# A change to a kernel

A Trainium2 kernel in raw Bass. Each change is traced through the code before it is run; then its result is given, and at the end why.

## The inputs

The reference program's inputs, by name, type and shape:

~~~text
x: float32 [16, 64, 512]
ctx_4096: float32 [16, 128, 512]
L0_xattn_Wq: float32 [512, 4096]
L0_xattn_Wk: float32 [512, 512]
L0_xattn_Wv: float32 [512, 512]
L0_xattn_Wo: float32 [4096, 512]
L0_attn_wq: float32 [512, 512]
L0_attn_wk: float32 [512, 512]
L0_attn_wv: float32 [512, 512]
L0_attn_wo: float32 [512, 512]
L0_ffn_router_weight: float32 [64, 512]
L0_ffn_router_bias: float32 [64]
L0_ffn_expert_bias: float32 [64, 512]
~~~

## The kernel

This version passes the check below. Parts that the changes do not touch are left out, as marked.

~~~python
from contextlib import ExitStack
import concourse.bass as bass
from concourse import mybir
import numpy as np
F32 = mybir.dt.float32
F32R = mybir.dt.float32r
ALU = mybir.AluOpType
ACT = mybir.ActivationFunctionType
AX = mybir.AxisListType
P = 128
D = 512
KT = D // P
B, NL, NC = 16, 64, 128
NK = NL + NC
TT = B * NL // P
# ... lines 16 to 18 left out
E = 64
# ... lines 20 to 22 left out
def wait_pos(eng, sem, value):
    if isinstance(value, int) and value <= 0:
        return
    eng.wait_ge(sem, value)
def wait_apart(eng, sem, value):
    if not isinstance(value, int):
# ... lines 29 to 35 left out
def load_wq(sp, env, c, i):
    wait_pos(sp, env["wq_low"], c - 1)
    row = (c // (2 * G)) * G + c % G
    sp.dma_start(env["wq_f"][:, i], env["wq"][bass.ds(row, 1)].rearrange("r p (k d) -> p (r k) d", k=KT))\
# ... lines 40 to 44 left out
def low_wq(dve, env, c, i):
    dve.wait_ge(env["wq_high"], c + 1)
    dve.tensor_tensor(env["wq_split"][1][:, i], env["wq_f"][:, i], env["wq_split"][0][:, i].bitcast(F32),
                      ALU.subtract).then_inc(env["wq_low"], 1)
def next_stage_views(env):
    xnT, q_all, wq_f, wq_split = env["xnT"], env["q_all"], env["wq_f"], env["wq_split"]
    env["c_w_f"] = [q_all[:, 0, i * KT:(i + 1) * KT, :] for i in range(2)]
    env["c_w"] = {name: [xnT[n][:, :, i * D:(i + 1) * D] for i in range(2)] for n, name in enumerate("kq")}
    env["c_rows"] = [q_all[:, 1, i, :] for i in range(G)]
    env["c_xn"], env["d_xn"] = (wq_f[:, i].rearrange("p k n -> p (k n)") for i in range(2))
    env["c_xT"], env["d_xT"] = ([w[:, i] for w in wq_split] for i in range(2))
# ... lines 56 to 61 left out
def c_low_slice(dve, env, n, k):
    high, low = (w[:, k, :] for w in env["c_w"]["kq"[n]])
    dve.wait_ge(env["c_w_high"], KT * n + k + 1)
    dve.tensor_tensor(low, env["c_w_f"][n][:, k, :], high.bitcast(F32), ALU.subtract).then_inc(env["c_w_low"], 1)
def c_weights_split(n):
    return KT * min(n + 1, 2) + max(n - 1, 0)
def c_tile(env, t):
    return env["x1"][:, bass.ds(t, 1), :].rearrange("p t d -> p (t d)")
# ... lines 70 to 74 left out
def c_inverse_deviation(pool, env, t):
    wait_apart(pool, env["c_stats_ready"], 2 * t + 2)
    pool.tensor_scalar(env["c_var"][:], env["c_mv"][:, 1:2], EPS, None, ALU.add).then_inc(env["c_var_ready"], 1)
# ... lines 78 to 80 left out
def c_normalised(dve, env, t):
    dve.wait_ge(env["c_rstd_ready"], t + 1)
    wait_pos(dve, env["c_xT_ps"], t)
    dve.tensor_scalar(env["c_xn"], c_tile(env, t), env["c_mv"][:, 0:1], env["c_rstd"][:], ALU.subtract, ALU.mult)\
        .then_inc(env["c_xn_ready"], 1)
def c_x_turned(pe, env, t, bank):
    pe.wait_ge(env["c_xn_ready"], t + 1)
    for k in range(KT):
        last = pe.transpose(bank[:, k * P:(k + 1) * P], env["c_xn"][:, k * P:(k + 1) * P], env["ident"][:])
    last.then_inc(env["c_xT_ps"], 1)
def c_high_x(act, env, t, bank):
    act.wait_ge(env["c_xT_ps"], t + 1)
    wait_pos(act, env["vp_ps"], t)
    act.activation(env["c_xT"][0].rearrange("p k n -> p (k n)"), bank[:], ACT.Copy).then_inc(env["c_xT_high"], 1)
def c_low_x(dve, env, t, bank):
    high, low = (a.rearrange("p k n -> p (k n)") for a in env["c_xT"])
    dve.wait_ge(env["c_xT_high"], t + 1)
    dve.tensor_tensor(low, bank[:], high.bitcast(F32), ALU.subtract).then_inc(env["c_xT_low"], 1)
def stage_keys_values(nc, env):
    ctx = ExitStack()
    with ctx:
        def sb(name, shape, dt=F32):
            return ctx.enter_context(nc.sbuf_tensor(name, shape, dt))
        def ps(name):
            return ctx.enter_context(nc.psum_tensor(name, [P, 512], F32))
        def sem(name):
            return ctx.enter_context(nc.semaphore(name))
        x1, xnT, ident = env["x1"], env["xnT"], env["ident"]
        wk_f = sb("wk_f", [P, KT, D])
        wv_f = sb("wv_f", [P, KT, D])
        wk = [sb(f"wk_{n}", [P, KT, D], F32R) for n in "hl"]
        wv = [sb(f"wv_{n}", [P, KT, D], F32R) for n in "hl"]
        ctx_f = [sb(f"ctx_f{i}", [P, KT, 2, NC]) for i in range(2)]
        seq = [[sb(f"seq{i}_{n}", [P, KT, 2 * NK], F32R) for n in "hl"] for i in range(2)]
# ... lines 115 to 119 left out
        xn = sb("a_xn", [P, 2, D])
# ... lines 121 to 125 left out
        ps_t = ps("a_ps_t")
        ps_k = [ps(f"a_ps_k{i}") for i in range(2)]
        ps_v = [ps(f"a_ps_v{i}") for i in range(3)]
# ... lines 129 to 151 left out
        def _(sp):
            def load(t, i):
                wait_pos(sp, xn_ready, t - 1)
                sp.dma_start(x1[:, bass.ds(t, 1), :], env["x"][bass.ds(t, 1)].rearrange("t p d -> p t d"))\
                    .then_inc(x_in[i], 16)
                wait_pos(sp, ctx_low, t - 1)
                sp.dma_start(ctx_f[i][:], env["ctxT"][bass.ds(t, 1)].rearrange("t p c -> p (t c)")
                             .rearrange("p (k b n) -> p k b n", k=KT, b=2)).then_inc(ctx_in[i], 16)
            def store(t, i):
                wait_apart(sp, k_out, HK * (t + 1))
                sp.wait_ge(v_out, 3 * (t + 1))
                sp.dma_start(env["kv_dram"][bass.ds(t, 1)].rearrange("t p c -> p (t c)"),
# ... lines 164 to 179 left out
        def _(pool):
            pool.memset(ident[:], 0.0).then_inc(ident_ready, 1)
            pool.wait_ge(ident_ready, 1)
            pool.affine_select(out=ident[:], in_=ident[:], compare_op=ALU.not_equal, fill=1.0, base=0,
                               pattern=[[-1, P]], channel_multiplier=1).then_inc(ident_ready, 1)
            pool.memset(minus_half[:], -0.5).then_inc(ident_ready, 1)
            def inverse_deviation(t, i):
                wait_apart(pool, ln_steps, 2 * t + 2)
                pool.tensor_scalar(var[:, i, :], mv[:, i, 1:2], EPS, None, ALU.add).then_inc(var_ready, 1)
                pool.wait_ge(var_ready, t + 1)
                pool.tensor_tensor(rstd[:, i, :], var[:, i, :], minus_half[:], ALU.pow).then_inc(rstd_ready, 1)
            def keep_latents(t, i):
                pool.wait_ge(lat_low, t + 1)
                for n in range(2):
                    last = pool.tensor_copy(xnT[n][:, :, bass.ds(t * P, P)], latents(seq[i][n]).bitcast(F32))
# ... lines 195 to 205 left out
        def _(act):
# ... lines 207 to 211 left out
            def split_latents(tb, i):
# ... lines 213 to 215 left out
                act.activation(latents(seq[i][0]), ps_t[:].rearrange("p (k n) -> p k n", k=KT),
# ... lines 217 to 225 left out
            for n, (f, _, _) in enumerate(weight_parts):
# ... lines 227 to 246 left out
        def _(dve):
            def layernorm(tb, i):
# ... lines 249 to 251 left out
                xt = x1[:, bass.ds(t, 1), :].rearrange("p t d -> p (t d)")
# ... lines 253 to 256 left out
                dve.tensor_scalar(xn[:, i, :], xt, mv[:, i, 0:1], rstd[:, i, :], ALU.subtract, ALU.mult)\
                    .then_inc(xn_ready, 1)
            def split_ctx(tb, i):
                t = 2 * tb + i
                dve.wait_ge(ctx_high, t + 1)
                dve.tensor_tensor(contexts(seq[i][1]), ctx_f[i][:], contexts(seq[i][0]).bitcast(F32),
                                  ALU.subtract).then_inc(ctx_low, 1)
            def split_latents(tb, i):
                t = 2 * tb + i
                dve.wait_ge(lat_high, t + 1)
                dve.tensor_tensor(latents(seq[i][1]), ps_t[:].rearrange("p (k n) -> p k n", k=KT),
                                  latents(seq[i][0]).bitcast(F32), ALU.subtract).then_inc(lat_low, 1)
# ... lines 269 to 276 left out
            for n, (f, _, _) in enumerate(weight_parts):
                high, low = split_parts[n]
                dve.wait_ge(w_high, n + 1)
                dve.tensor_tensor(low, f, high.bitcast(F32), ALU.subtract).then_inc(w_low, 1)
# ... lines 281 to 298 left out
        def _(pe):
            def transposes(t, i):
                pe.wait_ge(xn_ready, t + 1)
                wait_pos(pe, lat_low, t)
                for k in range(KT):
                    last = pe.transpose(ps_t[:, k * P:(k + 1) * P], xn[:, i, k * P:(k + 1) * P], ident[:])
# ... lines 305 to 349 left out
def stage_cross_attention(nc, env):
    ctx = ExitStack()
    with ctx:
        def sb(name, shape, dt=F32):
            return ctx.enter_context(nc.sbuf_tensor(name, shape, dt))
        def ps(name):
            return ctx.enter_context(nc.psum_tensor(name, [P, 512], F32))
        def sem(name):
            return ctx.enter_context(nc.semaphore(name))
# ... lines 359 to 364 left out
        x1, xnT, ident = env["x1"], env["xnT"], env["ident"]
        wq = env["wq_split"]
        wo_f = sb("wo_f", [P, 2, D])
        wo = [sb(f"wo_{n}", [P, WO_RING, D], F32R) for n in "hl"]
        kv_f = sb("kv_f", [P, 2, KV])
        kv = [sb(f"kv_{n}", [P, 2, KV], F32R) for n in "hl"]
        q_all = env["q_all"]
        q = [sb(f"q_{n}", [P, 2, G, NL], F32R) for n in "hl"]
        probs = [sb(f"probs{i}", [P, NL + 4 * NK]) for i in range(2)]
        pT_ctx = [sb(f"pT_ctx_{n}", [P, 512], F32R) for n in "hl"]
        pT_lat = [sb(f"pT_lat_{n}", [P, 512], F32R) for n in "hl"]
        oT = [sb(f"oT_{n}", [P, 2, G, P], F32R) for n in "hl"]
# ... lines 377 to 379 left out
        ps_q = [ps(f"ps_q{i}") for i in range(2)]
        ps_s = [ps(f"ps_s{i}") for i in range(2)]
        ps_tc, ps_tl, ps_o, ps_y = ps("ps_tc"), ps("ps_tl"), ps("ps_o"), ps("ps_y")
# ... lines 383 to 403 left out
        def _(sp):
            def load_kv(pair, i):
                wait_pos(sp, kv_low, pair - 1)
                t, h = pair % TT, pair // TT
                sp.dma_start(kv_f[:, i, :], env["kv_dram"][bass.ds(t, 1), :, bass.ds(h * KV, KV)]
# ... lines 409 to 428 left out
        def _(pool):
            def load_wo(w, i):
                wait_pos(pool, wo_low, w - 1)
                pool.dma_start(wo_f[:, i, :], env["wo"][bass.ds(w * HD, HD), :]).then_inc(wo_in[i], 16)
            def split_wo(w, i):
# ... lines 434 to 436 left out
                place = bass.ds(w % WO_RING, 1)
                pool.tensor_copy(wo[0][:, place, :], wo_f[:, i:i + 1, :]).then_inc(wo_high, 1)
                wait_apart(pool, wo_high, w + 1)
                pool.tensor_tensor(wo[1][:, place, :], wo_f[:, i:i + 1, :], wo[0][:, place, :].bitcast(F32),
                                   ALU.subtract).then_inc(wo_low, 1)
# ... lines 442 to 453 left out
        def step_queries(bi, k):
            return q_all[:, bass.ds((bi // 2) % 2, 1), :, bass.ds((bi % 2) * 4 * NL + k * NL, NL)]\
# ... lines 456 to 460 left out
        def tail_slice(bi, k):
            return 4 * bi + k - (STEPS - 2 * KT + 1) if isinstance(bi, int) else -1
        @block.scalar
        def _(act):
            def queries_out(c, i, parity, g):
                act.wait_ge(q_ps, c + 1)
                act.activation(q_all[:, bass.ds(parity, 1), bass.ds(g, 1), :].rearrange("p a g t -> p (a g t)"),
# ... lines 468 to 536 left out
        def _(dve):
            def low_kv(pair, i):
                dve.wait_ge(kv_high, pair + 1)
                dve.tensor_tensor(kv[1][:, i, :], kv_f[:, i, :], kv[0][:, i, :].bitcast(F32), ALU.subtract)\
                    .then_inc(kv_low, 1)
            def low_q(bi, k):
                dve.wait_ge(q_high, 4 * bi + k + 1)
                dve.tensor_tensor(q[1][:, k % 2], step_queries(bi, k), q[0][:, k % 2].bitcast(F32), ALU.subtract)\
# ... lines 545 to 552 left out
            def normalise(bi, k):
# ... lines 554 to 557 left out
                for j in range(4):
                    p = probs[i][:, NL + j * NK:NL + (j + 1) * NK]
                    last = dve.tensor_scalar(p, p, rsum[:, i, j:j + 1], None, ALU.mult)
                last.then_inc(probs_ready, 1)
            def low_probs(bi, k):
                n, rows = 4 * bi + k, slice(k % 2 * NL, k % 2 * NL + NL)
                dve.wait_ge(pT_high, 2 * n + 1)
                dve.tensor_tensor(pT_ctx[1][:], ps_tc[:], pT_ctx[0][:].bitcast(F32), ALU.subtract).then_inc(pT_low, 1)
                dve.wait_ge(pT_high, 2 * n + 2)
                dve.tensor_tensor(pT_lat[1][rows, :], ps_tl[rows, :], pT_lat[0][rows, :].bitcast(F32), ALU.subtract)\
                    .then_inc(pT_low, 1)
            def add_output(pair):
                dve.wait_ge(y_head, (pair + 1) * G)
                xt = x1[:, bass.ds(pair % TT, 1), :].rearrange("p t d -> p (t d)")
                dve.tensor_tensor(xt, ps_y[:], xt, ALU.add).then_inc(x_added, 1)
            def low_out(bi, k):
                dve.wait_ge(oT_high, 4 * bi + k + 1)
                cols = slice(k % 2 * NL, (k % 2 + 1) * NL)
                dve.tensor_tensor(oT[1][:, k // 2, :, cols], ps_o[:].rearrange("p (g t) -> p g t", g=G),
                                  oT[0][:, k // 2, :, cols].bitcast(F32), ALU.subtract).then_inc(oT_low, 1)
            def body(bi, wqs=4, first=False, last=False):
                for k in range(4):
                    row_max(bi, k)
                    if k % 2 and not first:
                        add_output(2 * bi + k // 2 - 2)
# ... lines 583 to 613 left out
            add_output(STEPS // 2 - 2)
            c_low_x(dve, env, 0, ps_q[0])
            c_low_slice(dve, env, 1, KT - 1)
            add_output(STEPS // 2 - 1)
        @block.tensor
        def _(pe):
# ... lines 620 to 623 left out
            def queries(c, i, half):
                pe.wait_ge(wq_low, c + 1)
                wait_pos(pe, q_out, c - 1)
                product(ps_q[i][:], [(wq[a][:, i, t, :], xnT[b][:, t, bass.ds(half * HT, HT)])
# ... lines 628 to 642 left out
            def transposes(bi, k):
# ... lines 644 to 646 left out
                for j in range(4):
                    start = NL + j * NK + (NL if s else 0)
                    last = pe.transpose(ps_tc[:, j * P:(j + 1) * P], probs[s][:, start:start + NC], ident[:])
                last.then_inc(pT_ps, 1)
                for j in range(4):
                    if s:
                        last = pe.transpose(ps_tl[:, j * P:(j + 1) * P], probs[s][:, j * NK:j * NK + P], ident[:])
                    else:
                        start = NL + j * NK + NC
                        last = pe.transpose(ps_tl[0:NL, j * P:(j + 1) * P], probs[s][:, start:start + NL], ident[:])
                last.then_inc(pT_ps, 1)
            def output_product(pair, i, heads):
                if 0 in heads:
                    pe.wait_ge(oT_low, 2 * (pair + 1))
                    wait_pos(pe, x_added, pair)
                for g in heads:
                    w = pair // TT * G + g
                    pe.wait_ge(wo_low, w + 1)
                    for n, (a, b) in enumerate(PASSES):
                        last = pe.matmul(ps_y[:], oT[a][:, i, g, :], wo[b][:, bass.ds(w % WO_RING, 1), :]
                                         .rearrange("p w d -> p (w d)"), start=(g == 0 and n == 0),
                                         stop=(g == G - 1 and n == 2))
                    last.then_inc(y_head, 1)
# ... lines 670 to 682 left out
            def body(bi, next_queries=True, first=False, last=False):
                for k in range(4):
# ... lines 685 to 687 left out
                    if not (first and k < 3):
                        output_product(pair, i, range(head, head + 3))
                    transposes(bi, k)
                    if not (first and k < 3):
                        output_product(pair, i, range(head + 3, head + 4))
# ... lines 693 to 705 left out
            output_product(STEPS // 2 - 2, 0, range(G // 2, G))
            output_product(STEPS // 2 - 1, 1, range(G))
def stage_self_attention_and_experts(nc, env):
    ctx = ExitStack()
    with ctx:
        def sb(name, shape, dt=F32):
            return ctx.enter_context(nc.sbuf_tensor(name, shape, dt))
        def ps(name):
            return ctx.enter_context(nc.psum_tensor(name, [P, 512], F32))
        def sem(name):
            return ctx.enter_context(nc.semaphore(name))
        x1, ident, minus_half = env["x1"], env["ident"], env["minus_half"]
# ... lines 718 to 720 left out
        w = dict(env["c_w"], **{n: [sb(f"c_w{n}_{p}", [P, KT, D], F32R) for p in "hl"] for n in "vo"})
        ident_r = sb("ident_r", [P, P], F32R)
        cmask_f, cmask = sb("c_mask_f", [P, D]), sb("c_mask", [P, D], F32R)
        bmask = sb("c_bmask", [P, 4])
        cos, sin = sb("c_cos", [P, SD]), sb("c_sin", [P, SD])
        xT = env["c_xT"]
        rows = iter(env["c_rows"])
        rot_a, rot_b = ({n: next(rows) for n in "kq"} for _ in range(2))
        kT = [sb(f"c_kT_{p}", [P, 4, P], F32R) for p in "hl"]
        qz = [[sb(f"qz{i}_{p}", [P, 4, 2, P], F32R) for p in "hl"] for i in range(2)]
        kblk = [[sb(f"kblk{s}_{p}", [P, 4, 4, NL], F32R) for p in "hl"] for s in range(2)]
        v_f, v_swap = next(rows), next(rows)
        vz = [[sb(f"vz{i}_{p}", [P, 2, D], F32R) for p in "hl"] for i in range(2)]
        probs = [next(rows) for _ in range(2)]
        nmax, psum_p, rsum = (sb(n, [P, 2, 8]) for n in ("c_nmax", "c_psum", "c_rsum"))
        pT = [sb(f"c_pT_{p}", [P, 4, P], F32R) for p in "hl"]
        oT = [sb(f"c_oT_{p}", [P, 2, 4, P], F32R) for p in "hl"]
        ps_t = ps("c_ps_t")
        ps_p = [ps(f"c_ps_p{i}") for i in range(2)]
        ps_s = [ps(f"c_ps_s{i}") for i in range(2)]
        ps_pt = ps("c_ps_pt")
        ps_o = ps("c_ps_o")
        rw = [sb(f"rw_{p}", [P, KT, E], F32R) for p in "hl"]
        eb = [sb(f"eb_{p}", [E, D], F32R) for p in "hl"]
# ... lines 745 to 757 stand in the diff
        tables = sem("c_tables")
        qz_zeroed, vz_zeroed = sem("qz_zeroed"), [sem("vz_zeroed0"), sem("vz_zeroed1")]
        xT_low = env["c_xT_low"]
        kp_ps, qp_ps, vp_ps = sem("kp_ps"), sem("qp_ps"), env["vp_ps"]
        k_turned, q_turned = sem("k_turned"), sem("q_turned")
        k_rot, q_rot = sem("k_rot"), sem("q_rot")
        kT_ps, kT_high, kT_low = sem("c_kT_ps"), sem("c_kT_high"), sem("c_kT_low")
        qT_ps, qz_high, qz_low = sem("c_qT_ps"), sem("c_qz_high"), sem("c_qz_low")
        kblk_ready = sem("kblk_ready")
        v_out = sem("v_out_c")
        v_swapped = sem("v_swapped")
        vz_high, vz_low = sem("vz_high"), sem("vz_low")
        vz_even = sem("vz_even")
        s_ps, max_ready = sem("c_s_ps"), sem("c_max_ready")
        exp_done, rsum_ready = sem("c_exp_done"), sem("c_rsum_ready")
        probs_ready = sem("c_probs_ready")
        pT_ps, pT_high, pT_low = sem("c_pT_ps"), sem("c_pT_high"), sem("c_pT_low")
        o_ps, oT_high, oT_low = sem("c_o_ps"), sem("c_oT_high"), sem("c_oT_low")
        y_ps, x_added = sem("c_y_ps"), sem("c_x_added")
        d_stored = sem("d_stored")
        d_stats_ready = sem("d_stats_ready")
        d_var_ready, d_rstd_ready = sem("d_var_ready"), sem("d_rstd_ready")
        d_xn_ready = sem("d_xn_ready")
        d_xT_ps, d_xT_high, d_xT_low = sem("d_xT_ps"), sem("d_xT_high"), sem("d_xT_low")
        l_ps = sem("l_ps")
        steps = sem("d_steps")
        d_exp_done = sem("d_exp_done")
        chosen_ready = sem("chosen_ready")
        wT_ps, wT_high, wT_low = sem("wT_ps"), sem("wT_high"), sem("wT_low")
        d_y_ps, y_part, y_ready = sem("d_y_ps"), sem("y_part"), sem("y_ready")
        block = ctx.enter_context(nc.Block())
        def tile(t):
            return x1[:, bass.ds(t, 1), :].rearrange("p t d -> p (t d)")
        def is_last(t):
            return isinstance(t, int) and t == TT - 1
        def has_two_after(t):
            return not isinstance(t, int) or t < TT - 2
        def run(eng, slot):
            def two_tiles(tb):
                for i in range(2):
                    for o in range(4):
                        slot(2 * tb + i, i, o)
            two_tiles(0)
            with eng.Fori(1, TT // 2 - 1) as tb:
                two_tiles(tb)
# ... lines 803 to 808 stand in the diff
            rows = slice(h * NL, (h + 1) * NL)
            src = (v_f if j == h else v_swap)[rows, :]
            def heads(a):
                return a.rearrange("p (g h d) -> p g h d", h=2, d=SD)[:, :, h, :]
            return [heads(vz[i][p][rows, j, :]) for p in range(2)], heads(src)
        def own_columns(a):
            return a[:].rearrange("p o j (c n) -> p o (j c) n", c=2)[:, :, 0:4:3, :]
        def batches(a):
            return a[:].rearrange("p (o j n) -> p o j n", o=4, j=2)
        def output_block(o, q):
            rows = slice(32 * q, 32 * q + 32)
            return rows, ps_o[rows, :].rearrange("p (j q n) -> p j q n", j=2, q=4)[:, :, q, :]
        @block.sync
        def _(sp):
            for i, (dst, src) in enumerate(((cos, "cos"), (sin, "sin"), (bmask, "bmask"), (cmask_f, "cmask"))):
                if i == 3:
                    c_load_w(sp, env, 2)
                sp.dma_start(dst[:], env[src]).then_inc(table_in[i], 16)
            c_load_w(sp, env, 3)
            sp.dma_start(rbias[:], env["router_bias"].unsqueeze(0).broadcast_to([P, E])).then_inc(table_in[4], 16)
            def swap(t):
                sp.wait_ge(v_out, t + 1)
                wait_pos(sp, vz_low, t)
                for h in range(2):
                    sp.dma_start(v_swap[h * NL:(h + 1) * NL, :], v_f[(1 - h) * NL:(2 - h) * NL, :])\
# ... lines 834 to 840 stand in the diff
            sp.dma_start(w_f[0][:, :, 0:E], env["router_wT"].rearrange("(k p) e -> p k e", p=P)).then_inc(w_in[4], 16)
            sp.wait_ge(w_low, c_weights_split(3))
            sp.dma_start(w_f[1][0:E, 0, :], env["expert_bias"]).then_inc(w_in[5], 16)
            swap(2)
            with sp.Fori(3, TT) as t:
                swap(t)
                store(t - 3)
            for t in range(TT - 3, TT):
                store(t)
            sp.wait_ge(d_stored, 16 * TT)
        @block.gpsimd
        def _(pool):
            def d_inverse_deviation(t):
                wait_apart(pool, d_stats_ready, 2 * t + 2)
                pool.tensor_scalar(d_var[:], d_mv[:, 1:2], EPS, None, ALU.add).then_inc(d_var_ready, 1)
                pool.wait_ge(d_var_ready, t + 1)
                pool.tensor_tensor(d_rstd[:], d_var[:], minus_half[:], ALU.pow).then_inc(d_rstd_ready, 1)
            def rotate(t, n, turned, rot):
                pool.wait_ge(turned, t + 1)
                pool.tensor_tensor(rot_a[n][:], rot_a[n][:], rot_b[n][:], ALU.add).then_inc(rot, 1)
            def spread_keys(t, s):
                pool.wait_ge(kT_low, t + 1)
                wait_pos(pool, s_ps, 2 * (2 * t + s - 1))
                for p in range(2):
                    k = kT[p][:, 2 * s:2 * s + 2, :].rearrange("p a (j n) -> p (a j) n", j=2).bitcast(F32)
                    last = pool.tensor_tensor(kblk[s][p][:], k.unsqueeze(2).broadcast_to([P, 4, 4, NL]),
                                              bmask[:].unsqueeze(1).unsqueeze(3).broadcast_to([P, 4, 4, NL]), ALU.mult)
                last.then_inc(kblk_ready, 1)
            def low_values(t, i):
                pool.wait_ge(vz_high, t + 1)
                for h in range(2):
# ... lines 872 to 874 left out
                    for j in range(2):
                        dst, src = value_block(i, j, h)
                        last = pool.tensor_tensor(dst[1], src, dst[0].bitcast(F32), ALU.subtract)
# ... lines 878 to 893 left out
            def slot(t, i, o):
                if o == 0 and has_experts(t):
                    d_inverse_deviation(t - 2)
                if is_last(t):
# ... lines 898 to 913 left out
        def _(act):
            def copy(out, in_):
                return act.activation(out, in_, ACT.Copy)
            def split_w(n):
                act.wait_ge(w_in[n], 16)
                copy(w[names[n]][0][:], w_f[n % 2]).then_inc(w_high, 1)
            def high_k(t):
                act.wait_ge(kT_ps, t + 1)
                wait_pos(act, kblk_ready, 2 * t)
                copy(kT[0][:].rearrange("p k n -> p (k n)"), ps_t[:]).then_inc(kT_high, 1)
            def high_q(t, i):
                act.wait_ge(qT_ps, t + 1)
                wait_pos(act, s_ps, 4 * (t - 1))
                act.activation(own_columns(qz[i][0]), batches(ps_t), ACT.Copy, scale=SCALE).then_inc(qz_high, 1)
            def values_out(t):
                act.wait_ge(vp_ps, t + 1)
                wait_pos(act, vz_low, t)
                copy(v_f[:], ps_p[0][:]).then_inc(v_out, 1)
            def high_values(t, i):
                act.wait_ge(v_swapped, 32 * (t + 1))
                if isinstance(t, int) and t < 2:
                    act.wait_ge(vz_zeroed[i], 1)
                wait_pos(act, o_ps, 4 * (t - 1))
                for j in range(2):
                    for h in range(2):
                        dst, src = value_block(i, j, h)
                        last = copy(dst[0], src)
# ... lines 941 to 949 left out
            def high_probs(m):
                act.wait_ge(pT_ps, m + 1)
                wait_pos(act, o_ps, m)
                copy(pT[0][:].rearrange("p k n -> p (k n)"), ps_pt[:]).then_inc(pT_high, 1)
            def high_out(t, i, o):
                m = 4 * t + o
                act.wait_ge(o_ps, m + 1)
                if o == 0:
                    wait_pos(act, y_ps, t - 1)
                for q in range(4):
                    rows, src = output_block(o, q)
# ... lines 961 to 977 stand in the diff
            copy(ident_r[:], ident[:]).then_inc(tables, 1)
            split_w(2)
            act.wait_ge(qz_zeroed, 1)
            high_q(0, 0)
            c_high_x(act, env, 1, ps_t)
            values_out(0)
            exponential(0, 0)
            high_values(0, 0)
            exponential(1, 1)
            def slot(t, i, o):
                m = 4 * t + o
                more = not is_last(t)
                high_probs(m)
                if o == 1 and has_experts(t):
# ... lines 992 to 997 stand in the diff
                    high_values(t + 1, 1 - i)
                if not (isinstance(m, int) and m == 0):
                    high_out(*before(t, i, o))
                if o == 1 and more:
                    high_q(t + 1, 1 - i)
                if o == 2 and has_two_after(t):
                    c_high_x(act, env, t + 2, ps_t)
                if o == 2 and has_experts(t):
                    d_exponential(t - 2)
                if more or o < 2:
                    exponential(m + 2, o % 2)
                if o == 0 and more:
                    high_k(t + 1)
                if isinstance(m, int) and m == 2:
                    split_w(3)
                if isinstance(m, int) and m == 5:
                    act.wait_ge(w_in[4], 16)
                    copy(rw[0][:], w_f[0][:, :, 0:E]).then_inc(w_high, 1)
                    act.wait_ge(w_in[5], 16)
# ... lines 1017 to 1026 stand in the diff
                return dve.tensor_tensor(out, a, b.bitcast(F32), ALU.subtract)
            def low_w(n):
                dve.wait_ge(w_high, c_weights_split(n))
                sub(w[names[n]][1][:], w_f[n % 2], w[names[n]][0][:]).then_inc(w_low, 1)
            def flat(a):
                return a[:].rearrange("p k n -> p (k n)")
            def turn(t, n, proj, bank, turned, rot_T):
                dve.wait_ge(proj, t + 1)
                wait_pos(dve, rot_T, t)
                heads = "p (h d) -> p h d"
                dve.tensor_tensor(rot_a[n][:].rearrange(heads, d=SD), bank[:].rearrange(heads, d=SD),
                                  cos[:].unsqueeze(1).broadcast_to([P, D // SD, SD]), ALU.mult)
                pairs = "p (h c e) -> p h c e"
                for e in range(2):
                    last = dve.tensor_tensor(
                        rot_b[n][:].rearrange(pairs, c=SD // 2, e=2)[:, :, :, e],
                        bank[:].rearrange(pairs, c=SD // 2, e=2)[:, :, :, 1 - e],
                        sin[:].rearrange("p (c e) -> p c e", e=2)[:, :, e].unsqueeze(1)
                        .broadcast_to([P, D // SD, SD // 2]), ALU.mult)
                last.then_inc(turned, 1)
            def low_k(t):
                dve.wait_ge(kT_high, t + 1)
                sub(flat(kT[1]), ps_t[:], flat(kT[0])).then_inc(kT_low, 1)
            def low_q(t, i):
                dve.wait_ge(qz_high, t + 1)
                for o in range(4):
                    last = dve.scalar_tensor_tensor(own_columns(qz[i][1])[:, o], batches(ps_t)[:, o], SCALE,
                                                    own_columns(qz[i][0])[:, o].bitcast(F32), ALU.mult, ALU.subtract)
# ... lines 1055 to 1062 left out
            def divide_by_sum(m, b):
# ... lines 1064 to 1066 left out
                dve.tensor_tensor(heads(probs[b]), heads(probs[b]), per_head(rsum, b), ALU.mult)\
                    .then_inc(probs_ready, 1)
            def low_probs(m):
                dve.wait_ge(pT_high, m + 1)
                sub(flat(pT[1]), ps_pt[:], flat(pT[0])).then_inc(pT_low, 1)
            def low_out(t, i, o):
                m = 4 * t + o
                dve.wait_ge(oT_high, m + 1)
                for q in range(4):
                    rows, src = output_block(o, q)
                    dst = [oT[p][rows, i, o, :].rearrange("p (j n) -> p j n", j=2) for p in range(2)]
                    last = sub(dst[1], src, dst[0])
                last.then_inc(oT_low, 1)
            def add_output(t):
                dve.wait_ge(y_ps, t + 1)
                dve.tensor_tensor(tile(t), ps_p[1][:], tile(t), ALU.add).then_inc(x_added, 1)
            def d_statistics(t):
                wait_apart(dve, x_added, t + 1)
                dve.bn_stats(d_stats[:], tile(t)).then_inc(d_stats_ready, 1)
                wait_apart(dve, d_stats_ready, 2 * t + 1)
# ... lines 1087 to 1100 stand in the diff
                def step(n, instruction):
                    instruction.then_inc(steps, 1)
                    wait_apart(dve, steps, 7 * t + n)
                dve.wait_ge(d_exp_done, t + 1)
                step(3, dve.reciprocal(d_rsum[:], d_psum[:]))
# ... lines 1106 to 1122 stand in the diff
                dve.wait_ge(table_in[i], 16)
            turn(0, "k", kp_ps, ps_p[0], k_turned, kT_ps)
            dve.memset(vz[0][0][:].bitcast(F32), 0.0)
            turn(0, "q", qp_ps, ps_p[1], q_turned, qT_ps)
            dve.memset(vz[0][1][:].bitcast(F32), 0.0).then_inc(vz_zeroed[0], 1)
            low_k(0)
            low_w(2)
            dve.wait_ge(qz_zeroed, 1)
            low_q(0, 0)
            c_low_x(dve, env, 1, ps_t)
            row_max(0, 0)
            row_max(1, 1)
            divide_by_sum(0, 0)
            turn(1, "k", kp_ps, ps_p[0], k_turned, kT_ps)
            def slot(t, i, o):
                m = 4 * t + o
                more = not is_last(t)
                if o == 1 and more:
                    low_k(t + 1)
                if more or o < 3:
                    divide_by_sum(m + 1, (o + 1) % 2)
                low_probs(m)
                if has_experts(t):
                    if o == 0:
                        d_normalised(t - 2)
                    if o == 1:
                        d_low_x(t - 2)
                    if o == 2:
                        d_logits(t - 2)
                    if o == 3:
# ... lines 1153 to 1159 stand in the diff
                if o == 0 and has_two_after(t):
                    c_statistics(dve, env, t + 2)
                if o == 0 and more:
                    turn(t + 1, "q", qp_ps, ps_p[1], q_turned, qT_ps)
                if o == 1 and more:
                    low_q(t + 1, 1 - i)
                if o == 1 and has_two_after(t):
                    c_normalised(dve, env, t + 2)
                if o == 2 and has_two_after(t):
                    c_low_x(dve, env, t + 2, ps_t)
                if o == 2 and has_experts(t):
# ... lines 1171 to 1178 stand in the diff
                    low_w(3)
                if isinstance(m, int) and m == 5:
                    dve.wait_ge(w_high, c_weights_split(4))
                    sub(rw[1][:], w_f[0][:, :, 0:E], rw[0][:]).then_inc(w_low, 1)
                    dve.wait_ge(w_high, c_weights_split(5))
                    sub(eb[1][:], w_f[1][0:E, 0, :], eb[0][:]).then_inc(w_low, 1)
# ... lines 1185 to 1200 stand in the diff
                for k in range(KT):
                    last = pe.transpose(ps_t[:, k * P:(k + 1) * P], src[:, k * P:(k + 1) * P], ident[:])
                last.then_inc(done, 1)
            def project(n, bank, done):
                ops = [(a, b, k) for a, b in PASSES for k in range(KT)]
                for c, (a, b, k) in enumerate(ops):
                    last = pe.matmul(bank[:], xT[a][:, k, :], w[n][b][:, k, :], start=(c == 0),
                                     stop=(c == len(ops) - 1))
                last.then_inc(done, 1)
            def x_turned(t):
                wait_pos(pe, qz_low, t)
                c_x_turned(pe, env, t, ps_t)
# ... lines 1213 to 1222 left out
            def k_turn(t):
                pe.wait_ge(k_rot, t + 1)
                pe.wait_ge(xT_low, t + 1)
                turn_tile(rot_a["k"], kT_ps)
            def q_turn(t):
                pe.wait_ge(q_rot, t + 1)
                pe.wait_ge(kT_low, t + 1)
                turn_tile(rot_a["q"], qT_ps)
# ... lines 1231 to 1245 left out
            def probs_turned(m, b):
                pe.wait_ge(probs_ready, m + 1)
                wait_pos(pe, pT_low, m)
                for q in range(4):
                    last = pe.transpose(ps_pt[:, q * P:(q + 1) * P], probs[b][:, q * P:(q + 1) * P], ident[:])
# ... lines 1251 to 1258 left out
                    for c, (a, b) in enumerate(PASSES):
                        last = pe.matmul(ps_o[:, j * 256:(j + 1) * 256], vz[i][a][:, j, o * P:(o + 1) * P],
                                         pT[b][:, :, j * NL:(j + 1) * NL], start=(c == 0), stop=(c == 2))
                last.then_inc(o_ps, 1)
            def output_product(t, i):
                pe.wait_ge(oT_low, 4 * (t + 1))
                if isinstance(t, int) and t + 3 > TT:
                    pe.wait_ge(x_added, t)
                else:
                    pe.wait_ge(q_turned, t + 3)
                for c, (a, b, k) in enumerate([(a, b, k) for a, b in PASSES for k in range(4)]):
# ... lines 1270 to 1292 stand in the diff
            q_project(0)
            k_turn(0)
            q_turn(0)
            x_turned(1)
            pe.wait_ge(w_low, c_weights_split(2))
            v_project(0)
            pe.wait_ge(tables, 1)
            scores(0, 0, 0)
            scores(0, 0, 1)
            k_project(1)
            def slot(t, i, o):
                more = not is_last(t)
                if o >= 2 and isinstance(t, int) and t == 1:
                    pe.wait_ge(w_low, c_weights_split(3 if o == 2 else 5))
                probs_turned(4 * t + o, o % 2)
                if o == 3 and has_experts(t):
                    d_w_turned(t - 2)
                if o < 2:
                    scores(t, i, o + 2)
                elif more:
                    scores(t + 1, 1 - i, o - 2)
                if o == 0 and more:
                    q_project(t + 1)
                    k_turn(t + 1)
                if o == 1 and more:
                    q_turn(t + 1)
                    v_project(t + 1)
# ... lines 1320 to 1329 stand in the diff
                    d_x_turned(t - 2)
                if o == 1 and has_experts(t):
                    router(t - 2)
# ... lines 1333 to 1343 stand in the diff
            return ctx.enter_context(nc.sbuf_tensor(name, shape, dt))
        def sem(name):
            return ctx.enter_context(nc.semaphore(name))
        env["ident"] = sb("ident", [P, P])
        env["minus_half"] = sb("minus_half", [P, 1])
        env["x1"] = sb("x1", [P, TT, D])
        env["kv_stored"] = [sem(f"kv_stored{i}") for i in range(2)]
        env["wq_in"] = [sem(f"wq_in{i}") for i in range(2)]
        env["wq_high"], env["wq_low"] = sem("wq_high"), sem("wq_low")
        env["q_ps"] = sem("q_ps")
        env["xnT"] = [sb(f"xnT_{n}", [P, KT, TT * P], F32R) for n in "hl"]
        env["wq_f"] = sb("wq_f", [P, 2, KT, HD])
        env["wq_split"] = [sb(f"wq_{n}", [P, 2, KT, HD], F32R) for n in "hl"]
# ... lines 1357 to 1371 left out
def kernel(**inputs):
# ... lines 1373 to 1375 left out
    order = np.arange(D).reshape(2, 2, 2, 4, SD).transpose(0, 2, 1, 3, 4).reshape(-1)
    half = np.arange(P) % NL
    angle = np.outer(half, 1.0 / 10000.0 ** (np.arange(0, SD, 2).astype(np.float32) / SD)).astype(np.float32)
    arrays = dict(
        x=a["x"].reshape(TT, P, D),
# ... lines 1381 to 1393 left out
    env = {n: nc.dram_tensor(f"in_{n}", v.shape, mybir.dt.from_np(v.dtype), kind="ExternalInput").ap()
           for n, v in arrays.items()}
    env["kv_dram"] = nc.dram_tensor("kv_dram", (TT, P, HK * KV), F32, kind="Internal").ap()
    env["out"] = nc.dram_tensor("out", (TT, P, D), F32, kind="ExternalOutput").ap()
    build(nc, **env)
    r = run_bass_kernel_spmd(nc, [{f"in_{n}": v for n, v in arrays.items()}], core_ids=[0])
    return r.results[0]["out"].reshape(B, NL, D)
~~~

## The check

Each version is built for the chip and then run in the instruction-level simulator with its race detector on. The run must end, and the outputs must be finite and agree with the reference within bounds. A version can fail by a data race, a semaphore race, a deadlock, NaN or inf, wrong values, a read of memory that it has not written, or a refusal by the build. The simulator fills memory that was never written with NaN and refuses most reads of bytes that still belong to an earlier tile. The race detector takes semaphore waits and drains, with what follows from them, as order. Queue order serves between TensorE's matmuls and transposes, except in the row-tile case below; on another engine it does not order a compute instruction's write after an earlier compute instruction's read, whatever the distance. It also counts as data races, when nothing orders them, two engines on one PSUM bank and 32-partition quadrant, reads included; two matmuls from different row tiles of one tiling mode into one bank and quadrant; and two Pool instructions in which different Q7 cores both read or both write the same 16 partitions, the cores being counted from each operand's start partition. A wait on an engine's compute instruction covers its earlier compute instructions. Most reads of SBUF or PSUM bytes last written under another tensor's name are refused, padding included.

## Change 1, to the kernel above

~~~diff
--- before.py
+++ after.py
@@ -745,13 +745,12 @@
         rbias = sb("rbias", [P, E])
         d_stats, d_mv = sb("d_stats", [P, 6]), sb("d_mv", [P, 2])
         d_var, d_rstd = sb("d_var", [P, 1]), sb("d_rstd", [P, 1])
-        d_xn, d_xT = env["d_xn"], env["d_xT"]
         logits, d_probs, rest, chosen = (sb(n, [P, E]) for n in ("logits", "d_probs", "rest", "chosen"))
         d_nmax, d_psum, d_rsum, wsum = (sb(n, [P, 1]) for n in ("d_nmax", "d_psum", "d_rsum", "wsum"))
         top = sb("top", [P, 8])
-        wT = [sb(f"wT_{p}", [E, P], F32R) for p in "hl"]
-        y = sb("y", [P, D])
-        ps_d = ps("ps_d")
+        wT = [[sb(f"wT{i}_{p}", [E, P], F32R) for p in "hl"] for i in range(2)]
+        d_own = dict(xn=env["d_xn"], xT=env["d_xT"], wT=wT[0], y=sb("y", [P, D])[:], bank=ps("ps_d"))
+        d_spare = dict(xn=env["c_xn"], xT=env["c_xT"], wT=wT[1], y=rot_a["k"], bank=ps_t)
         w_in = env["c_w_in"]
         table_in = [sem(f"c_table_in{i}") for i in range(5)]
         w_high, w_low = env["c_w_high"], env["c_w_low"]
@@ -803,6 +802,12 @@
             two_tiles(TT // 2 - 1)
         def has_experts(t):
             return not isinstance(t, int) or t >= 2
+        def experts_buffers(t):
+            return d_spare if isinstance(t, int) and t == TT - 2 else d_own
+        def used_before(t):
+            if not isinstance(t, int) or t < TT - 2:
+                return t
+            return 0 if t == TT - 2 else TT - 2
         def before(t, i, o):
             return (t, i, o - 1) if o else (t - 1, 1 - i, 3)
         def value_block(i, j, h):
@@ -834,7 +839,8 @@
                         .then_inc(v_swapped, 16)
             def store(t):
                 sp.wait_ge(y_ready, t + 1)
-                sp.dma_start(env["out"][bass.ds(t, 1)].rearrange("t p d -> p (t d)"), y[:]).then_inc(d_stored, 16)
+                sp.dma_start(env["out"][bass.ds(t, 1)].rearrange("t p d -> p (t d)"), experts_buffers(t)["y"])\
+                    .then_inc(d_stored, 16)
             swap(0)
             swap(1)
             sp.wait_ge(w_low, c_weights_split(2))
@@ -961,17 +967,19 @@
                     last = copy(oT[0][rows, i, o, :].rearrange("p (j n) -> p j n", j=2), src)
                 last.then_inc(oT_high, 1)
             def d_high_x(t):
+                d = experts_buffers(t)
                 act.wait_ge(d_xT_ps, t + 1)
-                wait_pos(act, l_ps, t)
-                copy(d_xT[0].rearrange("p k n -> p (k n)"), ps_d[:]).then_inc(d_xT_high, 1)
+                wait_pos(act, l_ps, used_before(t))
+                copy(d["xT"][0].rearrange("p k n -> p (k n)"), d["bank"][:]).then_inc(d_xT_high, 1)
             def d_exponential(t):
                 act.wait_ge(steps, 7 * t + 2)
                 act.activation(d_probs[:], logits[:], ACT.Exp, bias=d_nmax[:], accum_out=d_psum[:])\
                     .then_inc(d_exp_done, 1)
             def d_high_w(t):
+                d = experts_buffers(t)
                 act.wait_ge(wT_ps, t + 1)
-                wait_pos(act, d_y_ps, t)
-                copy(wT[0][:], ps_d[0:E, 0:P]).then_inc(wT_high, 1)
+                wait_pos(act, d_y_ps, used_before(t))
+                copy(d["wT"][0][:], d["bank"][0:E, 0:P]).then_inc(wT_high, 1)
             high_k(0)
             act.wait_ge(table_in[3], 16)
             copy(cmask[:], cmask_f[:])
@@ -992,6 +1000,8 @@
                     d_high_x(t - 2)
                 if o == 3 and has_experts(t):
                     d_high_w(t - 2)
+                if o == 3 and is_last(t):
+                    d_high_x(t - 1)
                 if o == 2 and more:
                     values_out(t + 1)
                 if o == 3 and more:
@@ -1017,10 +1027,11 @@
                     copy(eb[0][:], w_f[1][0:E, 0, :]).then_inc(w_high, 1)
             run(act, slot)
             high_out(TT - 1, 1, 3)
-            for t in range(TT - 2, TT):
-                d_high_x(t)
-                d_exponential(t)
-                d_high_w(t)
+            d_exponential(TT - 2)
+            d_high_w(TT - 2)
+            d_high_x(TT - 1)
+            d_exponential(TT - 1)
+            d_high_w(TT - 1)
         @block.vector
         def _(dve):
             def sub(out, a, b):
@@ -1087,14 +1098,16 @@
                 dve.bn_aggr(d_mv[:], d_stats[:]).then_inc(d_stats_ready, 1)
             def d_normalised(t):
                 dve.wait_ge(d_rstd_ready, t + 1)
-                dve.tensor_scalar(d_xn, tile(t), d_mv[:, 0:1], d_rstd[:], ALU.subtract, ALU.mult)\
+                dve.tensor_scalar(experts_buffers(t)["xn"], tile(t), d_mv[:, 0:1], d_rstd[:], ALU.subtract, ALU.mult)\
                     .then_inc(d_xn_ready, 1)
             def d_low_x(t):
+                d = experts_buffers(t)
                 dve.wait_ge(d_xT_high, t + 1)
-                sub(d_xT[1].rearrange("p k n -> p (k n)"), ps_d[:], d_xT[0].rearrange("p k n -> p (k n)")).then_inc(d_xT_low, 1)
+                sub(d["xT"][1].rearrange("p k n -> p (k n)"), d["bank"][:], d["xT"][0].rearrange("p k n -> p (k n)"))\
+                   .then_inc(d_xT_low, 1)
             def d_logits(t):
                 dve.wait_ge(l_ps, t + 1)
-                dve.tensor_tensor(logits[:], ps_d[:, 0:E], rbias[:], ALU.add).then_inc(steps, 1)
+                dve.tensor_tensor(logits[:], experts_buffers(t)["bank"][:, 0:E], rbias[:], ALU.add).then_inc(steps, 1)
                 dve.wait_ge(steps, 7 * t + 1)
                 dve.tensor_reduce(d_nmax[:], logits[:], AX.X, ALU.max, negate=True).then_inc(steps, 1)
             def d_choose(t):
@@ -1106,17 +1119,21 @@
                 step(4, dve.tensor_scalar(d_probs[:], d_probs[:], d_rsum[:], None, ALU.mult))
                 step(5, dve.max(top[:], d_probs[:]))
                 step(6, dve.match_replace(rest[:], top[:], d_probs[:], 0.0))
+                wait_pos(dve, wT_ps, t)
                 dve.tensor_tensor(chosen[:], d_probs[:], rest[:], ALU.subtract).then_inc(chosen_ready, 1)
                 step(7, dve.tensor_reduce(wsum[:], top[:], AX.X, ALU.add))
-                wait_pos(dve, d_stored, 16 * t)
-                dve.scalar_tensor_tensor(y[:], d_xn, wsum[:], tile(t), ALU.mult, ALU.add).then_inc(y_part, 1)
+                d = experts_buffers(t)
+                wait_pos(dve, d_stored, 16 * used_before(t))
+                dve.scalar_tensor_tensor(d["y"], d["xn"], wsum[:], tile(t), ALU.mult, ALU.add).then_inc(y_part, 1)
             def d_low_w(t):
+                d = experts_buffers(t)
                 dve.wait_ge(wT_high, t + 1)
-                sub(wT[1][:], ps_d[0:E, 0:P], wT[0][:]).then_inc(wT_low, 1)
+                sub(d["wT"][1][:], d["bank"][0:E, 0:P], d["wT"][0][:]).then_inc(wT_low, 1)
             def d_add(t):
+                d = experts_buffers(t)
                 dve.wait_ge(d_y_ps, t + 1)
                 dve.wait_ge(y_part, t + 1)
-                dve.tensor_tensor(y[:], y[:], ps_d[:], ALU.add).then_inc(y_ready, 1)
+                dve.tensor_tensor(d["y"], d["y"], d["bank"][:], ALU.add).then_inc(y_ready, 1)
             c_statistics(dve, env, 1)
             c_normalised(dve, env, 1)
             for i in range(2):
@@ -1153,7 +1170,7 @@
                         d_low_w(t - 2)
                 if not (isinstance(m, int) and m == 0):
                     low_out(*before(t, i, o))
-                if o == 3 and not (isinstance(t, int) and t == 0):
+                if o == (1 if is_last(t) else 3) and not (isinstance(t, int) and t == 0):
                     add_output(t - 1)
                 if more or o < 2:
                     row_max(m + 2, o % 2)
@@ -1171,8 +1188,12 @@
                     d_choose(t - 2)
                 if o == 3 and has_experts(t):
                     d_add(t - 2)
-                if o == 3 and not (isinstance(t, int) and t == 0):
+                if o == (1 if is_last(t) else 3) and not (isinstance(t, int) and t == 0):
                     d_statistics(t - 1)
+                if o == 2 and is_last(t):
+                    d_normalised(t - 1)
+                if o == 3 and is_last(t):
+                    d_low_x(t - 1)
                 if o == 3 and has_two_after(t):
                     turn(t + 2, "k", kp_ps, ps_p[0], k_turned, kT_ps)
                 if isinstance(m, int) and m == 2:
@@ -1185,16 +1206,18 @@
                     dve.wait_ge(table_in[4], 16)
             run(dve, slot)
             low_out(TT - 1, 1, 3)
-            for t in range(TT - 2, TT):
-                if t == TT - 1:
-                    add_output(t)
-                    d_statistics(t)
-                d_normalised(t)
-                d_low_x(t)
-                d_logits(t)
-                d_choose(t)
-                d_low_w(t)
-                d_add(t)
+            d_logits(TT - 2)
+            d_choose(TT - 2)
+            add_output(TT - 1)
+            d_statistics(TT - 1)
+            d_low_w(TT - 2)
+            d_normalised(TT - 1)
+            d_add(TT - 2)
+            d_low_x(TT - 1)
+            d_logits(TT - 1)
+            d_choose(TT - 1)
+            d_low_w(TT - 1)
+            d_add(TT - 1)
         @block.tensor
         def _(pe):
             def turn_tile(src, done):
@@ -1270,23 +1293,27 @@
                     last = pe.matmul(ps_p[1][:], oT[a][:, i, k, :], w["o"][b][:, k, :], start=(c == 0), stop=(c == 11))
                 last.then_inc(y_ps, 1)
             def d_x_turned(t):
+                d = experts_buffers(t)
                 pe.wait_ge(d_xn_ready, t + 1)
-                wait_pos(pe, y_ready, t)
+                wait_pos(pe, y_ready, used_before(t))
                 for k in range(KT):
-                    last = pe.transpose(ps_d[:, k * P:(k + 1) * P], d_xn[:, k * P:(k + 1) * P], ident[:])
+                    last = pe.transpose(d["bank"][:, k * P:(k + 1) * P], d["xn"][:, k * P:(k + 1) * P], ident[:])
                 last.then_inc(d_xT_ps, 1)
             def router(t):
+                d = experts_buffers(t)
                 pe.wait_ge(d_xT_low, t + 1)
                 for c, (a, b, k) in enumerate([(a, b, k) for a, b in PASSES for k in range(KT)]):
-                    last = pe.matmul(ps_d[:, 0:E], d_xT[a][:, k, :], rw[b][:, k, :], start=(c == 0), stop=(c == 11))
+                    last = pe.matmul(d["bank"][:, 0:E], d["xT"][a][:, k, :], rw[b][:, k, :], start=(c == 0),
+                                     stop=(c == 11))
                 last.then_inc(l_ps, 1)
             def d_w_turned(t):
                 wait_apart(pe, chosen_ready, t + 1)
-                pe.transpose(ps_d[0:E, 0:P], chosen[:], ident[:]).then_inc(wT_ps, 1)
+                pe.transpose(experts_buffers(t)["bank"][0:E, 0:P], chosen[:], ident[:]).then_inc(wT_ps, 1)
             def d_output(t):
+                d = experts_buffers(t)
                 pe.wait_ge(wT_low, t + 1)
                 for c, (a, b) in enumerate(PASSES):
-                    last = pe.matmul(ps_d[:], wT[a][:], eb[b][:], start=(c == 0), stop=(c == 2))
+                    last = pe.matmul(d["bank"][:], d["wT"][a][:], eb[b][:], start=(c == 0), stop=(c == 2))
                 last.then_inc(d_y_ps, 1)
             pe.wait_ge(w_low, c_weights_split(1))
             k_project(0)
@@ -1320,10 +1347,16 @@
                 if o == 2:
                     if has_two_after(t):
                         x_turned(t + 2)
-                    if not (isinstance(t, int) and t == 0):
+                    if not (isinstance(t, int) and t == 0 or is_last(t)):
                         output_product(t - 1, 1 - i)
+                if o == 0 and is_last(t):
+                    output_product(t - 1, 1 - i)
                 if o == 3 and has_experts(t):
                     d_output(t - 2)
+                if o == 2 and is_last(t):
+                    d_x_turned(t - 1)
+                if o == 3 and is_last(t):
+                    router(t - 1)
                 if o == 3 and has_two_after(t):
                     k_project(t + 2)
                 if o == 0 and has_experts(t):
@@ -1333,11 +1366,12 @@
                 outputs(t, i, o)
             run(pe, slot)
             output_product(TT - 1, 1)
-            for t in range(TT - 2, TT):
-                d_x_turned(t)
-                router(t)
-                d_w_turned(t)
-                d_output(t)
+            d_w_turned(TT - 2)
+            d_x_turned(TT - 1)
+            d_output(TT - 2)
+            router(TT - 1)
+            d_w_turned(TT - 1)
+            d_output(TT - 1)
 def build(nc, **env):
     with ExitStack() as ctx:
         def sb(name, shape, dt=F32):
~~~

### Trace

1. Hunks in order, with TT = 16*64/128 = 8, so tiles 6 and 7 are the special ones.
 - Setup: `wT` doubled. `d_own` holds env d_xn, d_xT, `wT[0]`, `y`, `ps_d`. `d_spare` holds c_xn, c_xT, `wT[1]`, `rot_a["k"]`, `ps_t`.
 - Helpers `experts_buffers` (tile 6 gets spare) and `used_before` (6 gives 0, 7 gives 6, otherwise t).
 - SP: `store` picks y by tile.
 - ACT: `d_high_x`, `d_high_w` by tile; `d_high_x(6)` in slot 7, o=3; new tail.
 - DVE: experts functions by tile; new `wT_ps` wait in `d_choose`; `d_stored` wait becomes `16 * used_before(t)`; add_output(6) and d_statistics(6) at slot 7, o=1; d_normalised(6) at o=2; d_low_x(6) at o=3; new tail.
 - PE: functions by tile; output_product(6) at slot 7, o=0; d_x_turned(6) at o=2; router(6) at o=3; new tail.

2. Loop arguments. `run` does tiles 0 and 1, then Fori 1..2 (tiles 2 to 5), then tiles 6 and 7 as Python integers. Experts calls with t-2 reach 0..3 in the loop, then 4 and 5: all own. SP's Fori stores 0..4, and 5, 6, 7 are integers. The integer tests therefore select spare only for tile 6.

3. Is ps_t free for d_x_turned(6)? Its earlier uses end with q_turn(7), high_q(7) and low_q(7) in slot 6, o=1. `d_x_turned` waits d_xn_ready >= 7, and d_normalised(6) is issued later on DVE than low_q(7), which waited qz_high 8. That covers both readers.

4. The c_xn and c_xT bytes. c_xn was last read by c_x_turned(7); c_low_x(7) on DVE waited c_xT_high, which followed c_xT_ps. c_xT was last read by v_project(7) on PE in slot 6; d_high_x(6) waits d_xT_ps >= 7, from a later PE instruction. The missing l_ps wait costs nothing.

5. rot_a["k"] as y of tile 6. Its last reader is k_turn(7), whose kT_ps leads through high_k(7) to low_k(7) on DVE, before d_choose(6). It is a full-width row AP, 512 fp32, matching the bank. The spare `wT` is written by ACT and DVE before d_output(6). These operands are legal SBUF or PSUM ones for their engines.

6. Could the early output product deadlock? output_product(6) waits oT_low >= 28 and x_added >= 6. m=27 has outputs in slot 6, o=3; high_out(6,0,3) and low_out(6,0,3) stand in slot 7, o=0, and before them DVE needs only probs_turned(28), which PE issued at the start of the slot. add_output(5) was in slot 6, o=3. add_output(6) at slot 7, o=1 gives x_added 7, as output_product(7) needs. No cycle.

7. Statistics moved early. d_statistics(6) overwrites d_mv, read by d_normalised(5) at o=0. d_low_x(5) at o=1 precedes it and waits d_xT_high 6, which rests on d_xn_ready 6 through PE. Pool's rstd for tile 6 follows d_stats_ready 14. Pool's last lines are left out; the diff leaves them as they were.

8. Slot 7, o=3: ACT does d_high_w(5), d_high_x(6), high_out(30). d_high_x(6) needs d_xT_ps 7, from d_xn_ready 7 at DVE o=2. PE's router(6) waits d_xT_low 7; DVE gives it after d_add(5), which needs d_y_ps 6 from d_output(5), issued before the router. It moves on.

9. The tail. DVE: logits 6, choose 6, add_output 7, statistics 7, low_w 6, normalised 7, add 6. PE: output_product 7, w_turned 6, x_turned 7, output 6. x_turned 7 needs d_xn_ready 8, which DVE gives before it waits for d_y_ps 7. No cycle. Writing own xn in d_normalised(7): the read in d_choose(5) is covered by y_part 6 in d_add(5). `chosen` for tile 7 waits wT_ps >= 7. `steps` runs to 42 after tile 5, 49 after tile 6, all awaited in order. wsum of tile 6 is read before y_part 7, which d_add(6) awaits.

10. d_stored. Does `wait_pos(dve, d_stored, 16 * used_before(t))` still count only finished stores? Before the change d_choose(t) waited for 16*t before writing y, so store(t), issued after y_ready t+1, could not start until all earlier stores had ended. One store was in flight at a time.

11. After the change, tile 5: d_choose(5) waits 80; d_add(5) raises y_ready to 6; SP issues store(5), raising d_stored from 80 to 96. Tile 6: used_before(6) = 0, so d_choose(6) waits for no store. d_add(6) waits only d_y_ps 7 and y_part 7, then y_ready is 7. SP's loop issues store(6) upon `sp.wait_ge(y_ready, t + 1)`, with no wait on d_stored between. store(6) raises the same semaphore toward 112.

12. Tile 7: d_choose(7) follows d_add(6) on DVE and waits d_stored >= 96, to protect own y, which store(5) reads. Nothing orders store(5)'s completion before store(6)'s start. Both [128, 512] stores spread over 16 engines, each posting +1. The Trainium skill's DMA page says completion is not FIFO per issuing engine, and that two DMAs in flight on one semaphore can fill each other's count. With 8 increments from store(5) and 8 from store(6), 96 is reached while store(5) is still reading y.

13. Does another wait close it? The only other d_stored wait printed is SP's final `16 * TT`, after all stores. The path to d_add(6) goes through PE, ACT and Pool semaphores, none raised by store(5). Being on one SP queue does not keep store(6)'s increments from counting toward 96 before store(5) has finished. The suspicion stands: different increments can meet the wait for 96. The overwrite of y beside store(5)'s read is its consequence.

14. Weighing: buffers, banks and tail order hold up. The fault is the d_stored wait of 96, met by increments of either store(5) or store(6). It exists by structure, so a detector that examines semaphore order should name it; the data race on y would come second. The remaining doubt is whether the checker accounts for two stores on one queue as separable. The forecast is a semaphore race.

Verdict before the run: it fails with a semaphore race (chance of passing: 12 in 100).

### Result

The version failed with a semaphore race.

~~~text
SemaphoreRace: DVE (I-6073) waits for semaphore $212 d_stored >= 96, which can be met by SP (I-4359) (incremented it to 96) and also by SP (I-4361) (incremented it to 112): on hardware the wait may pass after either.
~~~

## Trying a fix

Step 12 found this fault: the DVE wait is `d_choose(7)`'s for `d_stored` >= 96, I-4359 is `store(5)` reaching 96, and I-4361 is `store(6)` reaching 112. A repair must order `store(6)` after `store(5)`'s increments; a wait in SP's `store` does so without another semaphore.

~~~diff
--- before.py
+++ after.py
@@ -840,4 +840,6 @@
             def store(t):
                 sp.wait_ge(y_ready, t + 1)
+                if isinstance(t, int) and t == TT - 2:
+                    sp.wait_ge(d_stored, 16 * (TT - 2))
                 sp.dma_start(env["out"][bass.ds(t, 1)].rearrange("t p d -> p (t d)"), experts_buffers(t)["y"])\
                     .then_inc(d_stored, 16)
~~~

SP issues `store(6)` only after all 96 increments of stores 0 to 5, so its own increments cannot fill the count that `d_choose(7)` awaits. `store(7)` depends on that DVE wait, and the final wait counts all 128. `store(5)` needs nothing from SP's later work, so no cycle arises. The spare buffers remain. The main risk is a second fault, hidden until now, in the reordered tail or in Pool's left-out lines. Chance of passing: 86 in 100.

The patched version passed the check.

The run confirms the cure in the simulator; the patched version was not run on a chip. The cause's "A repair must order `store(6)` after `store(5)`'s increments" is too strong: a completion semaphore of its own for the spare buffer would also separate the counts. The wait gives up the overlap of those two stores, which read different buffers; the rest of the change stays, and `d_choose(6)` still waits for no store.

## Why change 1 failed

The rule behind the failure is in the Trainium skill's DMA page: two DMAs in flight on one semaphore can fill each other's count, and completion is not FIFO per issuing engine. Before the change, the wait for `16 * t` in `d_choose(t)` kept `store(t)` from starting until the earlier stores had ended.

A chip could be harmed too: `scalar_tensor_tensor` could overwrite y while an unfinished store still reads it. Whether the timing ever lines up is not shown.

The trace in hindsight. The forecast before the first run was right, and by the real cause. Steps 10 to 12 decided it, and step 13 found no other closing wait.

Step 6 is false in "before them DVE needs only probs_turned(28)": slot 7, o=0 also runs `divide_by_sum(29)` and `d_normalised(5)`, which waits `d_rstd_ready` >= 6, before `low_out`. This adds no cycle through the moved output product in the printed lines.

Step 7 partly rested on left-out Pool lines. The message settles step 14's doubt whether the checker separates two stores on one queue: it does. The patched version passed with the buffer sharing and tail order of steps 3 to 9 as they were.

To carry over. When a change gives one tile a second buffer and drops its wait on a shared DMA completion semaphore, check whether that wait also kept stores from overlapping. If it did, a later wait for an intermediate count needs a cure, such as a semaphore per buffer or a wait that keeps the later store from starting before that count is reached.
